# A change to a kernel

A Trainium2 kernel in Tile for eight cores. Each change is traced through the code before it is run; then its result is given, and at the end why.

## The inputs

From the reference program:

~~~python
kernel_name = 'mk_adj_seq_d2_adj_r2_4c0839'
_drawn_inputs = setup_float32
def setup_float32(seed: int=0):
    np.random.seed(seed)
    _w = jnp.asarray
    def _rec_inputs():
        import jax
        import jax.numpy as jnp
        _gk = jax.random.key(0)
        x = -0.0005207 + 1.001 * jax.random.normal(jax.random.fold_in(_gk, 1), (8, 2048, 128), jnp.float32)
        _a = jax.random.bernoulli(jax.random.fold_in(_gk, 2), 0.000976562, (8, 2048, 2048))
        _a = jnp.logical_or(_a, jnp.swapaxes(_a, -1, -2))
        _a = jnp.logical_or(_a, jnp.eye(2048, dtype=bool))
        _af = _a.astype(jnp.float32)
        _af = _af * jax.random.uniform(jax.random.fold_in(_gk, 3), (8, 2048, 2048), jnp.float32, 0.05, 1)
        adj = _af
        return (x, adj)
    x, adj = _rec_inputs()
    def _L0_gnn_setup():
        import jax, jax.numpy as jnp
        import numpy as np
        ALPHA = 0.2
        key = jax.random.key(0)
        ks = jax.random.split(key, 6)
        B, N, F_IN, F_OUT = (4, 2048, 128, 128)
        return {'input': jax.random.normal(ks[0], (B, N, F_IN), dtype=jnp.float32), 'adj': jax.random.uniform(ks[1], (B, N, N), dtype=jnp.float32), 'W': jax.random.normal(ks[2], (F_IN, F_OUT), dtype=jnp.float32) * (np.sqrt(2.0) / np.sqrt(F_IN)), 'a1': jax.random.normal(ks[3], (F_OUT, 1), dtype=jnp.float32) * 0.1, 'a2': jax.random.normal(ks[4], (F_OUT, 1), dtype=jnp.float32) * 0.1, 'bias': jax.random.normal(ks[5], (N, F_OUT), dtype=jnp.float32) * 0.02}
    _L0_gnn_all = _L0_gnn_setup()
    _L0_gnn_in = {k: v for k, v in _L0_gnn_all.items() if k in ('W', 'a1', 'a2', 'bias')}
    del _L0_gnn_all
    def _L1_gnn_setup():
        import jax, jax.numpy as jnp
        import numpy as np
        BN_EPS = 1e-05
        key = jax.random.key(0)
        k1, k2, k3, k4 = jax.random.split(key, 4)
        B, N, F = (4, 2048, 128)
        x = jax.random.normal(k1, (B, N, F), dtype=jnp.float32)
        adj = jax.random.uniform(k2, (B, N, N), dtype=jnp.float32)
        W = jax.random.normal(k3, (F, F), dtype=jnp.float32) * (1.0 / np.sqrt(F))
        b = jax.random.normal(k4, (F,), dtype=jnp.float32) * 0.01
        gamma = jnp.ones((F,), dtype=jnp.float32)
        beta = jnp.zeros((F,), dtype=jnp.float32)
        return {'x': x, 'adj': adj, 'W': W, 'b': b, 'gamma': gamma, 'beta': beta}
    _L1_gnn_all = _L1_gnn_setup()
    _L1_gnn_in = {k: v for k, v in _L1_gnn_all.items() if k in ('W', 'b', 'gamma', 'beta')}
    del _L1_gnn_all
    return {'x': x, 'adj': adj, 'L0_gnn_W': _L0_gnn_in['W'], 'L0_gnn_a1': _L0_gnn_in['a1'], 'L0_gnn_a2': _L0_gnn_in['a2'], 'L0_gnn_bias': _L0_gnn_in['bias'], 'L1_gnn_W': _L1_gnn_in['W'], 'L1_gnn_b': _L1_gnn_in['b'], 'L1_gnn_gamma': _L1_gnn_in['gamma'], 'L1_gnn_beta': _L1_gnn_in['beta']}
def setup_float32(seed=0):
    import zlib
    import numpy as np
    out = dict(_drawn_inputs(seed))
    spreads = {'L1_gnn_gamma': (1.0, 0.2), 'L1_gnn_beta': (0.0, 0.1)}
    factors = {'L0_gnn_bias': 2.853, 'L1_gnn_b': 8.0}
    for name, (base, spread) in spreads.items():
        noise = np.random.default_rng([zlib.crc32(name.encode()), seed]).standard_normal(out[name].shape)
        drawn = base * np.exp(spread * noise) if base else spread * noise
        out[name] = jnp.asarray(drawn.astype(out[name].dtype))
    for name, factor in factors.items():
        out[name] = (out[name] * factor).astype(out[name].dtype)
    return out
def setup_inputs():
    return {k: jnp.asarray(v).astype(jnp.bfloat16) for k, v in setup_float32(0).items()}
~~~

## The kernel

This version passes the check below.

~~~python
from concourse import mybir
from concourse.libnrt import ArmIdentity
from concourse.kernels.custom_comms.operand import get_peer_info
from concourse.masks import make_identity
N, F, NB, NT = 2048, 128, 8, 16
FP, BF = mybir.dt.float32, mybir.dt.bfloat16
AF = mybir.ActivationFunctionType
ALU = mybir.AluOpType
AX = mybir.AxisListType.X
ET = mybir.EngineType
GROUP = [list(range(NB))]
DVE_ADD = (0, 3, 6, 9, 12, 14, 15)
def input_shard_spec():
    c = ("core_a", "core_b", "hbm")
    return {"x": (c, None, None), "adj": (c, None, None)}
def kernel(tc, ins, outs):
    nc = tc.nc
    x, adj, out = ins["x"], ins["adj"], outs[0]
    pa_of = {}
    for k in range(128):
        a = ArmIdentity(k, n=128)
        pa_of[a.logical] = a.pa
    with (
        tc.sbuf_pool(name="const", bufs=1) as cp,
        tc.sbuf_pool(name="work", bufs=3) as wp,
        tc.psum_pool(name="ps", bufs=1) as pp,
    ):
        def bank(k, name, shape=(128, 512), dt=FP):
            return pp.tile(list(shape), dt, tag=f"b{k}", name=name)
        def cs(c):
            return slice(c * 512, (c + 1) * 512)
        xT = cp.tile([128, 1, N], BF, name="xT")
        adjT = [cp.tile([128, 1, N], BF, name=f"adjT{j}") for j in range(NT)]
        bias = cp.tile([128, 4, 4, F], BF, name="bias")
        W = cp.tile([128, F], BF, name="W")
        W1 = cp.tile([128, F], BF, name="W1")
        a12 = cp.tile([128, 2, F], BF, name="a12")
        brow = cp.tile([1, F], BF, name="brow")
        gb = cp.tile([128, 2], BF, name="gb")
        every = cp.tile([128, NB, NT, F], BF, name="every")
        nc.sync.dma_start_transpose(out=xT[:], in_=x[0])
        nc.scalar.dma_start(out=W[:], in_=ins["L0_gnn_W"][:, :])
        for k, nm in enumerate(("L0_gnn_a1", "L0_gnn_a2")):
            nc.scalar.dma_start(
                out=a12[:, k, :],
                in_=ins[nm][:, :].rearrange("f u -> (u f)").partition_broadcast(128),
            )
        for j in range(NT):
            nc.sync.dma_start_transpose(out=adjT[j][:], in_=adj[0, :, j * 128:(j + 1) * 128])
        nc.gpsimd.dma_start(out=W1[:], in_=ins["L1_gnn_W"][:, :])
        nc.gpsimd.dma_start(out=brow[:], in_=ins["L1_gnn_b"][:].unsqueeze(0))
        nc.gpsimd.dma_start(out=gb[:, 0:1], in_=ins["L1_gnn_gamma"][:].unsqueeze(1))
        nc.gpsimd.dma_start(out=gb[:, 1:2], in_=ins["L1_gnn_beta"][:].unsqueeze(1))
        nc.gpsimd.dma_start(
            out=bias[:], in_=ins["L0_gnn_bias"][:, :].rearrange("(c p t) f -> p c t f", c=4, t=4))
        ident = cp.tile([128, 128], BF, name="ident")
        make_identity(nc, ident[:])
        identf = cp.tile([128, 128], FP, name="identf")
        nc.gpsimd.tensor_copy(identf[:], ident[:])
        ones = cp.tile([1, 128], BF, name="ones")
        nc.vector.memset(ones[:], 1.0)
        sel = cp.tile([16, 2], FP, name="sel")
        selv = identf[0:16, 0:16].rearrange("q (r s) -> q s r", s=2)
        nc.vector.tensor_reduce(out=sel[:], in_=selv, axis=AX, op=ALU.add)
        wa = cp.tile([128, 2], FP, name="wa")
        junk = cp.tile([128, F], FP, name="junk")
        for k in range(2):
            nc.vector.tensor_tensor_reduce(
                out=junk[:], in0=W[:], in1=a12[:, k, :], scale=1.0, scalar=0.0,
                op0=ALU.mult, op1=ALU.add, accum_out=wa[:, k:k + 1])
        wah = cp.tile([128, 2, 2], BF, name="wah")
        nc.vector.tensor_copy(wah[:, :, 0], wa[:])
        nc.vector.tensor_tensor(out=wah[:, :, 1], in0=wa[:], in1=wah[:, :, 0], op=ALU.subtract)
        wab = cp.tile([128, 2, 128], BF, name="wab")
        for k in range(2):
            nc.vector.tensor_copy(wab[:, k, :], wah[:, 0, k:k + 1].to_broadcast([128, 128]))
        f2p = bank(0, "f2p", (128, NT, 2))
        for t in range(NT):
            nc.tensor.matmul(f2p[:, t, :], lhsT=xT[:, 0, t * 128:(t + 1) * 128], rhs=wah[:, 1, :],
                             start=True, stop=True)
        f2 = cp.tile([128, NT], FP, name="f2")
        nc.vector.tensor_reduce(out=f2[:], in_=f2p[:], axis=AX, op=ALU.add)
        f2q = cp.tile([128, NT], FP, name="f2q")
        nc.vector.tensor_scalar(f2q[:], f2[:], 0.2, None, op0=ALU.mult)
        f1s = cp.tile([128, N], BF, name="f1s")
        f1q = cp.tile([128, N], BF, name="f1q")
        for c in range(4):
            f1p = bank(4 + c, f"f1p{c}")
            for k in range(2):
                nc.tensor.matmul(f1p[:], lhsT=wab[:, k, :], rhs=xT[:, 0, cs(c)],
                                 start=(k == 0), stop=(k == 1))
            nc.vector.tensor_scalar(f1s[:, cs(c)], f1p[:], 0.8, None, op0=ALU.mult)
            nc.scalar.activation(f1q[:, cs(c)], f1p[:], AF.Copy, scale=0.2)
        h = cp.tile([128, NT, F], FP, name="h")
        for c in range(4):
            hp = bank(c, f"hp{c}", (128, 4, F))
            for q in range(4):
                t = 4 * c + q
                nc.tensor.matmul(hp[:, q, :], lhsT=xT[:, 0, t * 128:(t + 1) * 128], rhs=W[:],
                                 start=True, stop=True)
            nc.scalar.activation(h[:, 4 * c:4 * c + 4, :], hp[:], AF.Copy)
        Z = cp.tile([128, NT], FP, name="Z")
        rz = cp.tile([128, NT], FP, name="rz")
        acc = [bank(c, f"acc{c}") for c in range(4)]
        for j in range(NT):
            u = wp.tile([128, N], BF, name="u")
            nc.vector.tensor_scalar(u[:], f1s[:], f2[:, j:j + 1], f2q[:, j:j + 1], op0=ALU.add, op1=ALU.max)
            e = wp.tile([128, N], BF, name="e", bufs=4)
            (nc.vector if j in DVE_ADD else nc.gpsimd).tensor_tensor(out=e[:], in0=u[:], in1=f1q[:], op=ALU.add)
            s = wp.tile([128, N], BF, name="s")
            nc.vector.tensor_tensor(out=s[:], in0=adjT[j][:, 0, :], in1=e[:], op=ALU.mult)
            P = wp.tile([128, N], BF, name="P")
            nc.scalar.activation(P[:], s[:], AF.Exp, accum_out=Z[:, j:j + 1])
            hn = wp.tile([128, F], BF, name="hn")
            nc.vector.reciprocal(rz[:, j:j + 1], Z[:, j:j + 1])
            nc.vector.tensor_scalar(hn[:], h[:, j, :], rz[:, j:j + 1], None, op0=ALU.mult)
            for c in range(4):
                nc.tensor.matmul(acc[c][:], lhsT=hn[:], rhs=P[:, cs(c)], start=(j == 0), stop=False)
        for c in range(4):
            av = acc[c][:].rearrange("f (p t) -> f t p", t=4)
            for t in range(4):
                nc.tensor.matmul(av[:, t, :], lhsT=bias[:, c, t, :], rhs=ident[:], start=False, stop=False,
                                 skip_group_check=True)
            nc.tensor.matmul(acc[c][:], lhsT=ident[:], rhs=xT[:, 0, cs(c)], start=False, stop=True)
        x1T = cp.tile([128, N], BF, name="x1T")
        S = cp.tile([128, NT, F], BF, name="S")
        sp = [bank(4 + c, f"sp{c}", (128, 4, F)) for c in range(4)]
        for c in range(4):
            nc.vector.tensor_copy(x1T[:, cs(c)], acc[c][:])
            for q in range(4):
                t = 4 * c + q
                nc.tensor.matmul(sp[c][:, q, :], lhsT=ones[:], rhs=brow[:], start=True, stop=False)
                nc.tensor.matmul(sp[c][:, q, :], lhsT=x1T[:, t * 128:(t + 1) * 128], rhs=W1[:],
                                 start=False, stop=True)
            nc.scalar.activation(S[:, 4 * c:4 * c + 4, :], sp[c][:], AF.Copy)
        y = [bank(c, f"y{c}") for c in range(4)]
        bst = cp.tile([128, 4, 6], FP, name="bst")
        for lo, hi in ((0, 4), (4, 8), (8, 12), (12, 16)):
            for c in range(4):
                for m in range(lo, hi):
                    nc.tensor.matmul(y[c][:], lhsT=S[:, m, :], rhs=adjT[m][:, 0, cs(c)],
                                     start=(m == 0), stop=(m == NT - 1))
                if hi == NT:
                    nc.vector.bn_stats(bst[:, c, :], y[c][:])
        x1n = cp.tile([128, 4, 4, F], BF, name="x1n")
        x1v = x1T[:].rearrange("f (c p t) -> f c t p", c=4, t=4)
        for c in range(4):
            tp = bank(4 + c, f"tp{c}", (128, 4, F), BF)
            for t in range(4):
                nc.tensor.transpose(tp[:, t, :], x1v[:, c, t, :], ident[:])
            nc.scalar.activation(x1n[:, c], tp[:], AF.Copy)
        mv = cp.tile([128, 2], FP, name="mv")
        nc.vector.bn_aggr(mv[:], bst[:])
        st = cp.tile([128, 2], FP, name="st")
        nc.vector.tensor_copy(st[:, 0:1], mv[:, 0:1])
        nc.vector.scalar_tensor_tensor(out=st[:, 1:2], in0=mv[:, 0:1], scalar=mv[:, 0:1], in1=mv[:, 1:2],
                                       op0=ALU.mult, op1=ALU.add)
        stp = bank(4, "stp", (2, 128))
        nc.tensor.transpose(stp[:], st[:], identf[:])
        str_ = cp.tile([2, 128], FP, name="str_")
        nc.vector.tensor_copy(str_[:], stp[:])
        gat = cp.tile([16, 128], FP, name="gat")
        eps = cp.tile([128, 1], FP, name="eps")
        nc.vector.memset(eps[:], 1e-5)
        nc.vector.tensor_copy(gat[:, 0:16], S[0:16, 0, 0:16])
        with tc.collective(replica_groups=GROUP, shared_outs=[every[:], gat[:]], sems=8) as cc:
            inc = cc.remote_dma_broadcast_einops(gat[:], str_[:], remote_sem=cc.sems[7],
                                                 repeat="R p f -> S (R p) f")
            cc.wait_inc(cc.sems[7], inc, acquire=[gat[:]])
            tot = bank(5, "tot", (128, 2))
            nc.tensor.matmul(tot[:], lhsT=gat[:], rhs=sel[:], start=True, stop=True)
            ms = cp.tile([128, 2], FP, name="ms")
            nc.vector.tensor_scalar(ms[:], tot[:], 1.0 / NB, None, op0=ALU.mult)
            nvar = cp.tile([128, 1], FP, name="nvar")
            nc.vector.scalar_tensor_tensor(out=nvar[:], in0=ms[:, 0:1], scalar=ms[:, 0:1], in1=ms[:, 1:2],
                                           op0=ALU.mult, op1=ALU.subtract)
            sd = cp.tile([128, 1], FP, name="sd")
            nc.scalar.activation(sd[:], nvar[:], AF.Sqrt, bias=eps[:], scale=-1.0)
            rs = cp.tile([128, 1], FP, name="rs")
            nc.vector.reciprocal(rs[:], sd[:])
            A = cp.tile([128, 1], FP, name="A")
            nc.vector.tensor_tensor(out=A[:], in0=rs[:], in1=gb[:, 0:1], op=ALU.mult)
            nB = cp.tile([128, 1], FP, name="nB")
            nc.vector.scalar_tensor_tensor(out=nB[:], in0=ms[:, 0:1], scalar=A[:], in1=gb[:, 1:2],
                                           op0=ALU.mult, op1=ALU.subtract)
            Bs = cp.tile([128, 1], FP, name="Bs")
            nc.vector.tensor_scalar(Bs[:], nB[:], -1.0, None, op0=ALU.mult)
            r = cp.tile([128, N], BF, name="r")
            rv = r[:].rearrange("f (c p t) -> f c t p", c=4, t=4)
            mine = cp.tile([128, 4, 4, F], BF, name="mine")
            for c in range(4):
                nc.scalar.activation(r[:, cs(c)], y[c][:], AF.Relu, bias=Bs[:], scale=A[:])
                rp = bank(4 + c, f"rp{c}", (128, 4, F), BF)
                for t in range(4):
                    nc.tensor.transpose(rp[:, t, :], rv[:, c, t, :], ident[:])
                nc.vector.tensor_tensor(out=mine[:, c], in0=rp[:], in1=x1n[:, c], op=ALU.add)
            def rows(q, lo, hi):
                v = out[q].rearrange("(c p t) f -> p c t f", c=4, t=4)
                return v[:, lo:hi]
            ev = every[:].rearrange("p r (c t) f -> p r c t f", c=4)
            for arm in tc.SwitchCoreId([ET.Pool, ET.SP, ET.Activation], n=128):
                rk = arm.logical % NB
                root = pa_of[arm.logical - rk]
                if rk == 0:
                    cc.wait_entry_barrier(synchronizes=[every[:]])
                    for k in range(2):
                        (nc.sync, nc.scalar)[k].dma_start(out=rows(0, 2 * k, 2 * k + 2), in_=mine[:, 2 * k:2 * k + 2])
                    for q in range(1, NB):
                        eng = bin(get_peer_info(pa_of[arm.logical + q], root).peer_dma_mask).count("1")
                        cc.wait_inc(cc.sems[q - 1], 2 * eng, acquire=[every[:, q]])
                        for k in range(2):
                            (nc.sync, nc.scalar)[k].dma_start(out=rows(q, 2 * k, 2 * k + 2),
                                                              in_=ev[:, q, 2 * k:2 * k + 2])
                else:
                    to = get_peer_info(arm.pa, root)
                    for k in range(2):
                        cc.remote_dma(ev[:, rk, 2 * k:2 * k + 2], mine[:, 2 * k:2 * k + 2], remote_sem=cc.sems[rk - 1],
                                      pid=to.peer_pid, routing_id=to.peer_routing_id,
                                      dma_engine_mask=to.peer_dma_mask)
~~~

## The check

Each version is built for the chip and then run in the instruction-level simulator with its race detector on. The run must end, and the outputs must be finite and agree with the reference within bounds. A version can fail by a data race, a semaphore race, a deadlock, NaN or inf, wrong values, a read of memory that it has not written, or a refusal by the build. The simulator fills memory that was never written with NaN and refuses most reads of bytes that still belong to an earlier tile. Tile gives a tile its slot at its first write; tiles of one tag take their slots in the order in which the code first writes them, while other ready work may be reordered; a deadlock over slots is found when the kernel is built. The race detector takes semaphore waits and drains, with what follows from them, as order. Queue order serves between TensorE's matmuls and transposes, except in the row-tile case below; on another engine it does not order a compute instruction's write after an earlier compute instruction's read, whatever the distance. It also counts as data races, when nothing orders them, two engines on one PSUM bank and 32-partition quadrant, reads included; two matmuls from different row tiles of one tiling mode into one bank and quadrant; and two Pool instructions in which different Q7 cores both read or both write the same 16 partitions, the cores being counted from each operand's start partition. A wait on an engine's compute instruction covers its earlier compute instructions. Most reads of SBUF or PSUM bytes last written under another tensor's name are refused, padding included.

## Change 1, to the kernel above

~~~diff
--- before.py
+++ after.py
@@ -9,7 +9,9 @@
 AX = mybir.AxisListType.X
 ET = mybir.EngineType
 GROUP = [list(range(NB))]
-DVE_ADD = (0, 3, 6, 9, 12, 14, 15)
+DVE_ADD = (0, 3, 5, 8, 11, 13)
+AHEAD = 4
+PIECES = ((0, 1), (1, 2), (2, 4))
 def input_shard_spec():
     c = ("core_a", "core_b", "hbm")
     return {"x": (c, None, None), "adj": (c, None, None)}
@@ -38,13 +40,13 @@
         brow = cp.tile([1, F], BF, name="brow")
         gb = cp.tile([128, 2], BF, name="gb")
         every = cp.tile([128, NB, NT, F], BF, name="every")
-        nc.sync.dma_start_transpose(out=xT[:], in_=x[0])
-        nc.scalar.dma_start(out=W[:], in_=ins["L0_gnn_W"][:, :])
+        nc.sync.dma_start(out=W[:], in_=ins["L0_gnn_W"][:, :])
         for k, nm in enumerate(("L0_gnn_a1", "L0_gnn_a2")):
-            nc.scalar.dma_start(
+            (nc.scalar, nc.sync)[k].dma_start(
                 out=a12[:, k, :],
                 in_=ins[nm][:, :].rearrange("f u -> (u f)").partition_broadcast(128),
             )
+        nc.sync.dma_start_transpose(out=xT[:], in_=x[0])
         for j in range(NT):
             nc.sync.dma_start_transpose(out=adjT[j][:], in_=adj[0, :, j * 128:(j + 1) * 128])
         nc.gpsimd.dma_start(out=W1[:], in_=ins["L1_gnn_W"][:, :])
@@ -59,9 +61,11 @@
         nc.gpsimd.tensor_copy(identf[:], ident[:])
         ones = cp.tile([1, 128], BF, name="ones")
         nc.vector.memset(ones[:], 1.0)
-        sel = cp.tile([16, 2], FP, name="sel")
+        sel = cp.tile([16, 3], FP, name="sel")
         selv = identf[0:16, 0:16].rearrange("q (r s) -> q s r", s=2)
-        nc.vector.tensor_reduce(out=sel[:], in_=selv, axis=AX, op=ALU.add)
+        nc.vector.tensor_reduce(out=sel[:, 1:3], in_=selv, axis=AX, op=ALU.add)
+        nc.vector.tensor_scalar(sel[:, 1:3], sel[:, 1:3], 1.0 / (NB * N), None, op0=ALU.mult)
+        nc.vector.tensor_scalar(sel[:, 0:1], sel[:, 1:2], -1.0, None, op0=ALU.mult)
         wa = cp.tile([128, 2], FP, name="wa")
         junk = cp.tile([128, F], FP, name="junk")
         for k in range(2):
@@ -71,9 +75,8 @@
         wah = cp.tile([128, 2, 2], BF, name="wah")
         nc.vector.tensor_copy(wah[:, :, 0], wa[:])
         nc.vector.tensor_tensor(out=wah[:, :, 1], in0=wa[:], in1=wah[:, :, 0], op=ALU.subtract)
-        wab = cp.tile([128, 2, 128], BF, name="wab")
-        for k in range(2):
-            nc.vector.tensor_copy(wab[:, k, :], wah[:, 0, k:k + 1].to_broadcast([128, 128]))
+        wab = cp.tile([128, 128], BF, name="wab")
+        nc.vector.tensor_copy(wab[:], wa[:, 0:1].to_broadcast([128, 128]))
         f2p = bank(0, "f2p", (128, NT, 2))
         for t in range(NT):
             nc.tensor.matmul(f2p[:, t, :], lhsT=xT[:, 0, t * 128:(t + 1) * 128], rhs=wah[:, 1, :],
@@ -86,11 +89,12 @@
         f1q = cp.tile([128, N], BF, name="f1q")
         for c in range(4):
             f1p = bank(4 + c, f"f1p{c}")
-            for k in range(2):
-                nc.tensor.matmul(f1p[:], lhsT=wab[:, k, :], rhs=xT[:, 0, cs(c)],
-                                 start=(k == 0), stop=(k == 1))
-            nc.vector.tensor_scalar(f1s[:, cs(c)], f1p[:], 0.8, None, op0=ALU.mult)
-            nc.scalar.activation(f1q[:, cs(c)], f1p[:], AF.Copy, scale=0.2)
+            nc.tensor.matmul(f1p[:], lhsT=wab[:], rhs=xT[:, 0, cs(c)], start=True, stop=True)
+            if c % 2:
+                nc.scalar.activation(f1s[:, cs(c)], f1p[:], AF.Copy, scale=0.8)
+            else:
+                nc.vector.tensor_scalar(f1s[:, cs(c)], f1p[:], 0.8, None, op0=ALU.mult)
+        nc.vector.tensor_scalar(f1q[:], f1s[:], 0.25, None, op0=ALU.mult)
         h = cp.tile([128, NT, F], FP, name="h")
         for c in range(4):
             hp = bank(c, f"hp{c}", (128, 4, F))
@@ -102,26 +106,32 @@
         Z = cp.tile([128, NT], FP, name="Z")
         rz = cp.tile([128, NT], FP, name="rz")
         acc = [bank(c, f"acc{c}") for c in range(4)]
+        ts = {}
+        def logits(j):
+            t = wp.tile([128, N], BF, name="t", bufs=9)
+            ts[j] = t
+            nc.vector.tensor_scalar(t[:], f1s[:], f2[:, j:j + 1], f2q[:, j:j + 1], op0=ALU.add, op1=ALU.max)
+            (nc.vector if j in DVE_ADD else nc.gpsimd).tensor_tensor(out=t[:], in0=t[:], in1=f1q[:], op=ALU.add)
+        for j in range(AHEAD):
+            logits(j)
         for j in range(NT):
-            u = wp.tile([128, N], BF, name="u")
-            nc.vector.tensor_scalar(u[:], f1s[:], f2[:, j:j + 1], f2q[:, j:j + 1], op0=ALU.add, op1=ALU.max)
-            e = wp.tile([128, N], BF, name="e", bufs=4)
-            (nc.vector if j in DVE_ADD else nc.gpsimd).tensor_tensor(out=e[:], in0=u[:], in1=f1q[:], op=ALU.add)
-            s = wp.tile([128, N], BF, name="s")
-            nc.vector.tensor_tensor(out=s[:], in0=adjT[j][:, 0, :], in1=e[:], op=ALU.mult)
-            P = wp.tile([128, N], BF, name="P")
-            nc.scalar.activation(P[:], s[:], AF.Exp, accum_out=Z[:, j:j + 1])
+            if j + AHEAD < NT:
+                logits(j + AHEAD)
+            t = ts[j]
+            nc.vector.tensor_tensor(out=t[:], in0=adjT[j][:, 0, :], in1=t[:], op=ALU.mult)
+            nc.scalar.activation(t[:], t[:], AF.Exp, accum_out=Z[:, j:j + 1])
             hn = wp.tile([128, F], BF, name="hn")
             nc.vector.reciprocal(rz[:, j:j + 1], Z[:, j:j + 1])
             nc.vector.tensor_scalar(hn[:], h[:, j, :], rz[:, j:j + 1], None, op0=ALU.mult)
+            if j == NT - 1:
+                for c in range(4):
+                    av = acc[c][:].rearrange("f (p t) -> f t p", t=4)
+                    for q in range(4):
+                        nc.tensor.matmul(av[:, q, :], lhsT=bias[:, c, q, :], rhs=ident[:], start=False, stop=False,
+                                         skip_group_check=True)
+                    nc.tensor.matmul(acc[c][:], lhsT=ident[:], rhs=xT[:, 0, cs(c)], start=False, stop=False)
             for c in range(4):
-                nc.tensor.matmul(acc[c][:], lhsT=hn[:], rhs=P[:, cs(c)], start=(j == 0), stop=False)
-        for c in range(4):
-            av = acc[c][:].rearrange("f (p t) -> f t p", t=4)
-            for t in range(4):
-                nc.tensor.matmul(av[:, t, :], lhsT=bias[:, c, t, :], rhs=ident[:], start=False, stop=False,
-                                 skip_group_check=True)
-            nc.tensor.matmul(acc[c][:], lhsT=ident[:], rhs=xT[:, 0, cs(c)], start=False, stop=True)
+                nc.tensor.matmul(acc[c][:], lhsT=hn[:], rhs=t[:, cs(c)], start=(j == 0), stop=(j == NT - 1))
         x1T = cp.tile([128, N], BF, name="x1T")
         S = cp.tile([128, NT, F], BF, name="S")
         sp = [bank(4 + c, f"sp{c}", (128, 4, F)) for c in range(4)]
@@ -134,14 +144,16 @@
                                  start=False, stop=True)
             nc.scalar.activation(S[:, 4 * c:4 * c + 4, :], sp[c][:], AF.Copy)
         y = [bank(c, f"y{c}") for c in range(4)]
-        bst = cp.tile([128, 4, 6], FP, name="bst")
+        sums = cp.tile([128, 4, 2], FP, name="sums")
         for lo, hi in ((0, 4), (4, 8), (8, 12), (12, 16)):
             for c in range(4):
                 for m in range(lo, hi):
                     nc.tensor.matmul(y[c][:], lhsT=S[:, m, :], rhs=adjT[m][:, 0, cs(c)],
                                      start=(m == 0), stop=(m == NT - 1))
                 if hi == NT:
-                    nc.vector.bn_stats(bst[:, c, :], y[c][:])
+                    nc.vector.tensor_reduce(out=sums[:, c, 0:1], in_=y[c][:], axis=AX, op=ALU.add)
+                    sq = wp.tile([128, 512], BF, name="sq")
+                    nc.scalar.activation(sq[:], y[c][:], AF.Square, accum_out=sums[:, c, 1:2])
         x1n = cp.tile([128, 4, 4, F], BF, name="x1n")
         x1v = x1T[:].rearrange("f (c p t) -> f c t p", c=4, t=4)
         for c in range(4):
@@ -149,42 +161,30 @@
             for t in range(4):
                 nc.tensor.transpose(tp[:, t, :], x1v[:, c, t, :], ident[:])
             nc.scalar.activation(x1n[:, c], tp[:], AF.Copy)
-        mv = cp.tile([128, 2], FP, name="mv")
-        nc.vector.bn_aggr(mv[:], bst[:])
-        st = cp.tile([128, 2], FP, name="st")
-        nc.vector.tensor_copy(st[:, 0:1], mv[:, 0:1])
-        nc.vector.scalar_tensor_tensor(out=st[:, 1:2], in0=mv[:, 0:1], scalar=mv[:, 0:1], in1=mv[:, 1:2],
-                                       op0=ALU.mult, op1=ALU.add)
         stp = bank(4, "stp", (2, 128))
-        nc.tensor.transpose(stp[:], st[:], identf[:])
+        for c in range(4):
+            nc.tensor.matmul(stp[:], lhsT=sums[:, c, :], rhs=identf[:], start=(c == 0), stop=(c == 3))
         str_ = cp.tile([2, 128], FP, name="str_")
         nc.vector.tensor_copy(str_[:], stp[:])
         gat = cp.tile([16, 128], FP, name="gat")
-        eps = cp.tile([128, 1], FP, name="eps")
-        nc.vector.memset(eps[:], 1e-5)
         nc.vector.tensor_copy(gat[:, 0:16], S[0:16, 0, 0:16])
-        with tc.collective(replica_groups=GROUP, shared_outs=[every[:], gat[:]], sems=8) as cc:
-            inc = cc.remote_dma_broadcast_einops(gat[:], str_[:], remote_sem=cc.sems[7],
+        with tc.collective(replica_groups=GROUP, shared_outs=[every[:], gat[:]], sems=7 * len(PIECES) + 1) as cc:
+            inc = cc.remote_dma_broadcast_einops(gat[:], str_[:], remote_sem=cc.sems[7 * len(PIECES)],
                                                  repeat="R p f -> S (R p) f")
-            cc.wait_inc(cc.sems[7], inc, acquire=[gat[:]])
-            tot = bank(5, "tot", (128, 2))
+            cc.wait_inc(cc.sems[7 * len(PIECES)], inc, acquire=[gat[:]])
+            tot = bank(5, "tot", (128, 3))
             nc.tensor.matmul(tot[:], lhsT=gat[:], rhs=sel[:], start=True, stop=True)
-            ms = cp.tile([128, 2], FP, name="ms")
-            nc.vector.tensor_scalar(ms[:], tot[:], 1.0 / NB, None, op0=ALU.mult)
-            nvar = cp.tile([128, 1], FP, name="nvar")
-            nc.vector.scalar_tensor_tensor(out=nvar[:], in0=ms[:, 0:1], scalar=ms[:, 0:1], in1=ms[:, 1:2],
-                                           op0=ALU.mult, op1=ALU.subtract)
-            sd = cp.tile([128, 1], FP, name="sd")
-            nc.scalar.activation(sd[:], nvar[:], AF.Sqrt, bias=eps[:], scale=-1.0)
+            ms = cp.tile([128, 3], FP, name="ms")
+            nc.vector.tensor_copy(ms[:], tot[:])
+            var = cp.tile([128, 1], FP, name="var")
+            nc.vector.tensor_scalar(var[:], ms[:, 0:1], ms[:, 1:2], ms[:, 2:3], op0=ALU.mult, op1=ALU.add)
             rs = cp.tile([128, 1], FP, name="rs")
-            nc.vector.reciprocal(rs[:], sd[:])
+            nc.gpsimd.tensor_scalar(rs[:], var[:], 1e-5, -0.5, op0=ALU.add, op1=ALU.pow)
             A = cp.tile([128, 1], FP, name="A")
             nc.vector.tensor_tensor(out=A[:], in0=rs[:], in1=gb[:, 0:1], op=ALU.mult)
-            nB = cp.tile([128, 1], FP, name="nB")
-            nc.vector.scalar_tensor_tensor(out=nB[:], in0=ms[:, 0:1], scalar=A[:], in1=gb[:, 1:2],
-                                           op0=ALU.mult, op1=ALU.subtract)
             Bs = cp.tile([128, 1], FP, name="Bs")
-            nc.vector.tensor_scalar(Bs[:], nB[:], -1.0, None, op0=ALU.mult)
+            nc.vector.scalar_tensor_tensor(out=Bs[:], in0=A[:], scalar=ms[:, 0:1], in1=gb[:, 1:2],
+                                           op0=ALU.mult, op1=ALU.add)
             r = cp.tile([128, N], BF, name="r")
             rv = r[:].rearrange("f (c p t) -> f c t p", c=4, t=4)
             mine = cp.tile([128, 4, 4, F], BF, name="mine")
@@ -203,17 +203,19 @@
                 root = pa_of[arm.logical - rk]
                 if rk == 0:
                     cc.wait_entry_barrier(synchronizes=[every[:]])
-                    for k in range(2):
-                        (nc.sync, nc.scalar)[k].dma_start(out=rows(0, 2 * k, 2 * k + 2), in_=mine[:, 2 * k:2 * k + 2])
-                    for q in range(1, NB):
-                        eng = bin(get_peer_info(pa_of[arm.logical + q], root).peer_dma_mask).count("1")
-                        cc.wait_inc(cc.sems[q - 1], 2 * eng, acquire=[every[:, q]])
-                        for k in range(2):
-                            (nc.sync, nc.scalar)[k].dma_start(out=rows(q, 2 * k, 2 * k + 2),
-                                                              in_=ev[:, q, 2 * k:2 * k + 2])
+                    k = 0
+                    for lo, hi in PIECES:
+                        (nc.sync, nc.scalar)[k % 2].dma_start(out=rows(0, lo, hi), in_=mine[:, lo:hi])
+                        k += 1
+                    for i, (lo, hi) in enumerate(PIECES):
+                        for q in (1, 4, 5, 2, 3, 6, 7):
+                            eng = bin(get_peer_info(pa_of[arm.logical + q], root).peer_dma_mask).count("1")
+                            cc.wait_inc(cc.sems[7 * i + q - 1], eng, acquire=[ev[:, q, lo:hi]])
+                            (nc.sync, nc.scalar)[k % 2].dma_start(out=rows(q, lo, hi), in_=ev[:, q, lo:hi])
+                            k += 1
                 else:
                     to = get_peer_info(arm.pa, root)
-                    for k in range(2):
-                        cc.remote_dma(ev[:, rk, 2 * k:2 * k + 2], mine[:, 2 * k:2 * k + 2], remote_sem=cc.sems[rk - 1],
+                    for i, (lo, hi) in enumerate(PIECES):
+                        cc.remote_dma(ev[:, rk, lo:hi], mine[:, lo:hi], remote_sem=cc.sems[7 * i + rk - 1],
                                       pid=to.peer_pid, routing_id=to.peer_routing_id,
                                       dma_engine_mask=to.peer_dma_mask)
~~~

### Trace

1. The diff, in order.
 - Constants: `DVE_ADD` has six members; `AHEAD = 4`; `PIECES` is (0,1), (1,2), (2,4).
 - Loads: `W` and `a12[:, 1]` move to the sync queue, ahead of the `xT` transpose.
 - `sel` grows to [16,3] and is scaled.
 - `wab` becomes one [128,128] bf16 tile; `f1p` takes one matmul; `f1s` is written by two engines; `f1q` is derived from `f1s`.
 - Main loop: tags u, e, s, P become one tag `t`, 9 slots, updated in place, with lookahead. Bias and residual matmuls move before the last `hn` matmuls.
 - Statistics: `sums` [128,4,2] and `sq` replace `bst`, `mv`, `st`; `stp` (b4) takes four matmuls.
 - Collective: 22 semaphores, `tot` [128,3], `var`, Pool `pow`, new `Bs`.
 - Output: three pieces per rank, one semaphore per piece and rank.

2. Loads. The slice `(nc.scalar, nc.sync)[k]` gives scalar for k=0 and sync for k=1, so both halves of `a12` are loaded, and as tracked dependencies both are written before the `wa` reductions read them. All 17 transposes stay on the sync queue, which is one transposing stream. The Trainium skill's DMA page restricts two streams that both transpose, and says a transpose beside ordinary DMAs needs nothing. Closed.

3. `sel`. `selv` puts s in the middle and reduces over r, so `sel[q, 1+s]` is 1 where q%2 == s. It is scaled by 1/(8·2048) = 1/16384 in place, with identical input and output elements. Column 0 is then minus column 1. All three columns are written before `rhs=sel[:]` reads them.

4. Logits algebra. `f1s` = 0.8·f1 and `f1q` = 0.25·0.8·f1 = 0.2·f1. Then max(0.8f1+f2, 0.2f2) + 0.2f1 = max(f1+f2, 0.2(f1+f2)), the leaky ReLU. Does dropping the low half of `wab` cost too much? The weights now carry bf16 rounding, at most about 0.2% to 0.4% per term. With f1 of order 1.6 and independent term errors, the logit error is about 0.005, comparable with the bf16 rounding of `f1s` and of the old `u` and `e`. `f2` still uses both halves through `wah[:, 1, :]`. No visible numeric failure follows.

5. `f1s` writers. c=0 and 2 are DVE on banks 4 and 6; c=1 and 3 are ACT on banks 5 and 7. The columns are disjoint and each bank has one reader. The full-width `f1q` read follows all four writes as tracked dependencies.

6. Slots of `t`. The preamble writes t0..t3. Trip 0 writes t4, then uses t0. Trip 4 writes t8, the ninth slot. Trip 5 writes t9, which needs t0 released; t0's last readers are the trip 0 matmuls. Could those wait on something behind t9? They need `hn` 0, `h` and banks 0..3 freed by the ACT copies of `hp`, none of which needs a later `t`. Trip 11 writes t15 and needs t6, from trip 6. Trips 12..15 allocate none. The needed tile is always five trips old, so no cycle forms.

7. In-place chain on `t`: DVE max, then DVE or Pool add, DVE multiply, ACT Exp, PE read. Each output coincides exactly with its input, so the partial-overlap hazard of the two-port modes does not arise; the two-input ops are outside those modes anyway. Cross-engine steps are RAW and WAW on one tile and get semaphores. Pool ops all start at partition 0, so the core mapping agrees. `ts[j]` fetches the right tile, and the inner loop uses `q`, so the name `t` survives until `rhs=t[:, cs(c)]`.

8. Accumulation in acc, banks 0..3. At j=0 `start=True` covers the whole 512-column bank and all partitions. For j=1..14 the matmuls add. At j=15 the bias and residual matmuls, all `start=False`, add on written columns, then the `hn` matmul closes with `stop=True`. Could the bias matmuls be hoisted before j=0's start? They write the same bank and tile as the earlier matmuls, so the tracked WAW keeps them behind. The sum has the same terms.

9. Space. The work tags drop from 13 slots of 4096 B to 9, while `sq` adds 3 × 1024 B. Use falls.

10. Statistics. `tensor_reduce` on DVE and `Square` on ACT both read y[c]'s bank. Is that a read-read collision? The Trainium skill's PSUM page counts ACT against DVE reads as a collision, but the dependency tracker serialises any same-bank pair of two engines within a tensor, so it closes. `accum_out` sums fp32 results, per the skill's activation-table page, so bf16 `sq` does not narrow the sum. `sq` has no reader; its fourth tile reuses the first after the ACT write.

11. `stp`: lhsT [128,2] against identity [128,128] gives [2,128]. The four groups accumulate from c=0 start to c=3 stop. Row 0 is the sum and row 1 the square sum over 2048 columns. `stp` needs `tp0` evacuated, as its predecessor in tag b4. Operands are both fp32.

12. After the gather, row 2R+p holds rank R, quantity p. `tot` columns are −mean, mean, E[y²]. `var` = (−mean)·mean + E[y²], correct. Both pointer scalars are fp32. `rs` = (var+1e-5)^−0.5 on Pool, from SBUF to SBUF, so no PSUM access. Whether Pool takes `ALU.pow` the Trainium skill does not say; nothing printed forbids it, which leaves a residual risk. A negative base would need cancellation beyond 1e-5; the old code formed the same mean square minus squared mean in fp32. `Bs` = A·(−mean)+beta, correct sign. `eps` and `nB` have no remaining readers.

13. Piece semaphores. Sender rk uses 7·i+rk−1; receiver q waits on 7·i+q−1. i=0, q=1 gives 0; i=1, q=4 gives 10; i=2, q=7 gives 20. The gather uses 21 and the total is 22. Each semaphore has a single sending DMA, worth `eng` (formerly two DMAs and 2·eng), so no other increment can satisfy a wait early.

14. Landing bytes. Pieces cover c 0, 1, 2..3 exactly. Each wait acquires `ev[:, q, lo:hi]`, precisely the bytes its output DMA reads. The q order is a permutation of 1..7, so every row is written once. The entry barrier still precedes rank 0's reads, and k runs 0..23, only alternating issuers.

15. Forecast. No fault survives. The riskiest access is the reuse of `t` slots under in-place updates, closed by the release of the tile five trips earlier; next is the piece semaphore indexing, closed by matching formulas. The remaining doubt is Pool `pow` and the looser f1 precision. The version is expected to pass.

Verdict before the run: it passes the check (chance of passing: 82 in 100).

### Result

The version was refused by the build.

~~~text
AssertionError: tensor_scalar on nc.gpsimd: op0=add and op1=pow must each be one of bypass, add, subtract, mult, max, min, is_equal, is_gt, is_ge, is_le, is_lt, the Pool engine's TENSOR_SCALAR op set (neuron-cc: NCC_IXCG966 "Instruction engine check failed (Pool)"; a bit-vector op pair is a Vector-engine-only form there, NCC_IBIR766). not_equal and the bit-vector ops run on nc.vector.tensor_scalar; divide, pow, mod and abs_max on neither engine's tensor_scalar
~~~

## Trying a fix

The build refuses a `tensor_scalar` on `nc.gpsimd` with op0=add and op1=pow. The only such call is the line that change 1 added for `rs`, with `op0=ALU.add, op1=ALU.pow`. Of the two operations add is in the Pool set that the message lists, and pow is not. Step 12 left this open as a residual risk. Moving the line to `nc.vector` would not help: the message says that pow is on neither engine's `tensor_scalar`. The repair must supply 1/sqrt(var + 1e-5) otherwise. The earlier kernel's ScalarE `Sqrt` with `eps` as bias, then the VectorE `reciprocal`, does so; `var` now has positive sign, so `scale=-1.0` stays out. `eps` must be written again. The other `tensor_scalar` calls use only add, max and mult, and the rest of the statistics change stays.

~~~diff
--- before.py
+++ after.py
@@ -168,4 +168,6 @@
         nc.vector.tensor_copy(str_[:], stp[:])
         gat = cp.tile([16, 128], FP, name="gat")
+        eps = cp.tile([128, 1], FP, name="eps")
+        nc.vector.memset(eps[:], 1e-5)
         nc.vector.tensor_copy(gat[:, 0:16], S[0:16, 0, 0:16])
         with tc.collective(replica_groups=GROUP, shared_outs=[every[:], gat[:]], sems=7 * len(PIECES) + 1) as cc:
@@ -180,5 +182,7 @@
             nc.vector.tensor_scalar(var[:], ms[:, 0:1], ms[:, 1:2], ms[:, 2:3], op0=ALU.mult, op1=ALU.add)
             rs = cp.tile([128, 1], FP, name="rs")
-            nc.gpsimd.tensor_scalar(rs[:], var[:], 1e-5, -0.5, op0=ALU.add, op1=ALU.pow)
+            sd = cp.tile([128, 1], FP, name="sd")
+            nc.scalar.activation(sd[:], var[:], AF.Sqrt, bias=eps[:], scale=1.0)
+            nc.vector.reciprocal(rs[:], sd[:])
             A = cp.tile([128, 1], FP, name="A")
             nc.vector.tensor_tensor(out=A[:], in0=rs[:], in1=gb[:, 0:1], op=ALU.mult)
~~~

No pow remains, and `Sqrt` with a pointer bias and `reciprocal` both stood in the passing version. `sd` is the root of var + 1e-5, so `rs` has the intended value and sign. The two tiles add 8 bytes per partition of data, while change 1 frees four work slots of 4096 bytes. The refusal stopped the build early, so a fault in the in-place `t` loop, the 22 semaphores or the piecewise sends could still show; the trace found none. Chance of passing: 83 in 100.

The patched version passed the check.

The run confirms that the patched version builds and that its outputs agree with the reference; it was not run on a chip. The patch cures the fault for the check. It gives up one part of the change: `rs` again takes a ScalarE `Sqrt` and a VectorE `reciprocal` in place of one Pool instruction, and the `eps` tile returns. The rest of the change stays, and no other printed line needs the same repair.

## Why change 1 failed

The deciding rule belongs to an instruction form on an engine: both ops of a `tensor_scalar` must be ones that the issuing engine's form offers. It comes from the builder, which states it in the refusal. Before the change these lines were protected because the addition of epsilon and the root were one ScalarE activation, with `eps` as its bias, and the inverse was `nc.vector.reciprocal`; no power was asked of any `tensor_scalar`.

On a chip. The build refuses this version, so no program exists and nothing reaches a chip.

The trace in hindsight. Step 12 reached the deciding line and left it open. It wrote "nothing printed forbids it", and the missing prohibition was then treated as leave to proceed. What the code showed was that `pow` appears nowhere in the passing kernel, that its printed `nc.gpsimd` lines were only `tensor_copy`, an add `tensor_tensor` and DMAs, and that the refused line is the only printed `tensor_scalar` issued on `nc.gpsimd`. The op set itself is a rule of the builder, known here from the message.

Step 15's "No fault survives" was false: the build refused the `pow` line. The step named the reuse of `t` slots as the riskiest access and ranked `pow` below it, as a remaining doubt.

Step 9's count holds. It gives 13 old slots of 4096 B: u, s and P have three each and e has four. Outside the work tags, `wab` also shrinks by 256 B per partition, which does not change the direction.

Step 7's "Each output coincides exactly with its input" is too wide: the max reads `f1s` and writes `t`, two separate tiles, so there is no partial overlap and its conclusion stands. Steps 6, 10, 11 and 13 agree with the patched version, which keeps those lines and passed.

To carry over. When a change gives an engine an ALU operation the passing kernel never used there, check that operation against that engine's set for that exact instruction form: here `pow` is refused in `tensor_scalar` on both engines, so moving the line to another engine is no repair.
